# A change to a kernel

A Trainium2 kernel in Tile for eight cores. Each change is traced through the code before it is run; then its result is given, and at the end why.

## The inputs

From the reference program:

~~~python
kernel_name = 'mk_decoder_postln_d1_seqx_r8_4e7def'
~~~

The reference program's inputs, by name, type and shape, before any split over the cores:

~~~text
x: bfloat16 [128, 64, 128]
ctx_1024: bfloat16 [128, 64, 128]
L0_attn_Wq: bfloat16 [128, 128]
L0_attn_bq: bfloat16 [128]
L0_attn_Wk: bfloat16 [128, 128]
L0_attn_bk: bfloat16 [128]
L0_attn_Wv: bfloat16 [128, 128]
L0_attn_bv: bfloat16 [128]
L0_attn_Wg: bfloat16 [128, 128]
L0_attn_bg: bfloat16 [128]
L0_attn_Wo: bfloat16 [128, 128]
L0_attn_bo: bfloat16 [128]
L0_attn_gamma: bfloat16 [128]
L0_attn_beta: bfloat16 [128]
L0_xattn_wq_w: bfloat16 [128, 128]
L0_xattn_wq_b: bfloat16 [128]
L0_xattn_wk_w: bfloat16 [128, 128]
L0_xattn_wk_b: bfloat16 [128]
L0_xattn_wv_w: bfloat16 [128, 128]
L0_xattn_wv_b: bfloat16 [128]
L0_xattn_wo_w: bfloat16 [128, 128]
L0_xattn_wo_b: bfloat16 [128]
L0_ffn_w_qkv: bfloat16 [128, 384]
L0_ffn_w_o: bfloat16 [128, 128]
L0_ffn_g1: bfloat16 [128]
L0_ffn_b1: bfloat16 [128]
L0_ffn_wg: bfloat16 [128, 8]
L0_ffn_w1: bfloat16 [8, 128, 512]
L0_ffn_bb1: bfloat16 [8, 512]
L0_ffn_w2: bfloat16 [8, 512, 128]
L0_ffn_bb2: bfloat16 [8, 128]
L0_ffn_g2: bfloat16 [128]
L0_ffn_b2: bfloat16 [128]
~~~

## The kernel

This version passes the check below.

~~~python
import math
import ml_dtypes
import numpy as np
from concourse import mybir
BF = mybir.dt.bfloat16
F32 = mybir.dt.float32
ACTF = mybir.ActivationFunctionType
ALU = mybir.AluOpType
AX = mybir.AxisListType
NT = 1024
RS8 = 1.0 / math.sqrt(8.0)
NS = 4
W = NT // NS
NB = 16 // NS
NTI = 8 // NS
NG = 4 // NS
OFFS = [0, 5, 10, 15]
LNEXP = "natural_log_exp_and_others"
GELU = "gelu_apprx_tanh_and_others"
def input_shard_spec():
    ax = ("core_a", "core_b", "hbm")
    return {"x": (ax, None, None), "ctx_1024": (ax, None, None)}
def tables():
    p = np.arange(128)
    q = np.arange(64)
    ident = np.eye(128)
    cen = np.eye(128) - 1.0 / 128
    ones = np.full((128, 128), 1.0 / 128)
    one1 = np.ones((128, 64))
    cmask = (q[None, :] >= (p % 64)[:, None]).astype(np.float64)
    cb = np.concatenate([ident, cen, ones, one1, cmask], axis=1).astype(ml_dtypes.bfloat16)
    maskj = ((p[:, None] % 32) // 8 == np.arange(4)[None, :]).astype(np.float64)
    d = q[None, :] - (p % 64)[:, None]
    ret = np.where(d >= 0, np.power(0.99, np.maximum(d, 0)) * RS8, 0.0)
    eps = np.full((128, 1), 1e-5)
    cf = np.concatenate([maskj, ret, eps], axis=1).astype(np.float32)
    return cb, cf
def kernel(tc, ins, outs):
    nc = tc.nc
    cb_np, cf_np = tables()
    cb_d = nc.inline_tensor(cb_np, name="cb_tab")
    cf_d = nc.inline_tensor(cf_np, name="cf_tab")
    V, S, T, G, SP = nc.vector, nc.scalar, nc.tensor, nc.gpsimd, nc.sync
    with (
        tc.sbuf_pool(name="const", bufs=1) as cp,
        tc.sbuf_pool(name="act", bufs=1) as ap_,
        tc.sbuf_pool(name="work", bufs=2) as wp,
    ):
        def after(inst, earlier):
            for e in earlier:
                tc.add_manual_dep(inst, e.name, mybir.DependencyInfo(mybir.DependencyClass.NoSync, mybir.DependencyReason.DATA), reason="order")
        acts = []
        def table(name):
            i = S.preload_act_table_set(name)
            after(getattr(i, "ins", i), acts)
            acts.clear()
            return getattr(i, "ins", i)
        def actq(**kw):
            i = S.activation(**kw)
            acts.append(getattr(i, "ins", i))
            return acts[-1]
        S.preload_act_table_set("sigmoid_and_others")
        xin = ap_.tile([128, 8, 128], BF, name="xin")
        cin = ap_.tile([128, 8, 128], BF, name="cin")
        cb = cp.tile([128, cb_np.shape[1]], BF, name="cb")
        cf = cp.tile([128, cf_np.shape[1]], F32, name="cf")
        xv = ins["x"].rearrange("b s d -> (b s) d").rearrange("(t p) d -> p t d", p=128)
        cv = ins["ctx_1024"].rearrange("b s d -> (b s) d").rearrange("(t p) d -> p t d", p=128)
        def wload(eng, key, shape=None, src=None, name=None):
            a = ins[key]
            t = cp.tile(shape or list(a.shape), BF, name=name or key)
            eng.dma_start(out=t[:], in_=src if src is not None else a[:, :])
            return t
        vec1 = ["L0_attn_bv", "L0_attn_bg", "L0_attn_bk", "L0_attn_bq", "L0_attn_gamma", "L0_attn_beta", "L0_attn_bo"]
        vec2 = ["L0_xattn_wq_b", "L0_xattn_wk_b", "L0_xattn_wv_b", "L0_xattn_wo_b", "L0_ffn_g1", "L0_ffn_b1"]
        rows1 = cp.tile([32, 128], BF, name="rows1")
        rows2 = cp.tile([32, 128], BF, name="rows2")
        SP.dma_start(out=xin[:, 0:4, :], in_=xv[:, 0:4, :])
        S.dma_start(out=cb[:], in_=cb_d[:, :])
        SP.dma_start(out=xin[:, 4:8, :], in_=xv[:, 4:8, :])
        wk = wload(S, "L0_attn_Wk")
        wq = wload(SP, "L0_attn_Wq")
        S.dma_start(out=cf[:], in_=cf_d[:, :])
        wv = wload(SP, "L0_attn_Wv")
        wg = wload(S, "L0_attn_Wg")
        for i, v in enumerate(vec1):
            G.dma_start(out=rows1[i:i + 1, :], in_=ins[v].rearrange("(o d) -> o d", o=1))
        x_wk = wload(SP, "L0_xattn_wk_w")
        x_wv = wload(SP, "L0_xattn_wv_w")
        SP.dma_start(out=cin[:], in_=cv)
        wo = wload(SP, "L0_attn_Wo")
        x_wq = wload(SP, "L0_xattn_wq_w")
        x_wo = wload(SP, "L0_xattn_wo_w")
        for i, v in enumerate(vec2):
            G.dma_start(out=rows2[i:i + 1, :], in_=ins[v].rearrange("(o d) -> o d", o=1))
        f_qkv = wload(SP, "L0_ffn_w_qkv")
        f_wo = wload(SP, "L0_ffn_w_o")
        f_wg = wload(SP, "L0_ffn_wg")
        f_bb2 = wload(SP, "L0_ffn_bb2")
        f_bb1 = wload(SP, "L0_ffn_bb1")
        w1 = wload(SP, "L0_ffn_w1", [128, 8, 512], ins["L0_ffn_w1"].rearrange("e d f -> d e f"))
        w2 = wload(SP, "L0_ffn_w2", [128, 8, 4, 128], ins["L0_ffn_w2"].rearrange("e (p c) d -> p e c d", c=4))
        g2b = cp.tile([128, 128], BF, name="g2b")
        b2b = cp.tile([128, 128], BF, name="b2b")
        for t, k in ((g2b, "L0_ffn_g2"), (b2b, "L0_ffn_b2")):
            SP.dma_start(out=t[:], in_=ins[k][:].partition_broadcast(128))
        ID = cb[:, 0:128]
        CEN = cb[:, 128:256]
        ONE = cb[:, 256:384]
        ONE1 = cb[0:1, 384:448]
        MSK = cb[:, 448:512]
        MJ = [cf[:, j:j + 1] for j in range(4)]
        RET = cf[:, 4:68]
        EPS = cf[:, 68:69]
        vx1 = ap_.tile([128, 16, 8, 32], BF, name="vx1")
        vx2 = ap_.tile([128, 16, 8, 18], BF, name="vx2")
        vx3 = ap_.tile([128, 16, 8, 18], BF, name="vx3")
        V.memset(vx1[:], 0.0)
        for v in (vx2, vx3):
            V.memset(v[:], 0.0)
            for h2 in range(2):
                G.memset(v[64 * h2:64 * h2 + 64, :, :, 9 * h2 + 8:9 * h2 + 9], 1.0)
        mhalf = cp.tile([128, 8], F32, name="mhalf")
        V.memset(mhalf[:], -0.5)
        psum = tc.psum_pool(name="psA", bufs=3)
        pp = psum.__enter__()
        def mi(n=512, dt=F32):
            return pp.tile([128, n], dt, name="mi", tag="mi", bufs=3)
        def zct():
            return pp.tile([128, W], F32, name="zc", tag="zc", bufs=2)
        def sc():
            return pp.tile([128, 512], F32, name="sc", tag="sc", bufs=3)
        def big(name):
            return ap_.tile([128, NT], BF, name=name)
        xT, cT, qT, kT, k2T, oT, x1T, x2T, gT, nT, hT = [
            big(n) for n in ("xT", "cT", "qT", "kT", "k2T", "oT", "x1T", "x2T", "gT", "nT", "hT")]
        qm = ap_.tile([128, 4, NT], BF, name="qm")
        pT = ap_.tile([128, 8, NT], BF, name="pT")
        osb = ap_.tile([128, 8, 128], BF, name="osb")
        rall = ap_.tile([128, 8, 32], F32, name="rall")
        cols1 = cp.tile([128, 32], F32, name="cols1")
        cols2 = cp.tile([128, 32], F32, name="cols2")
        colsb = cp.tile([128, 2, 32], BF, name="colsb")
        bb1c = cp.tile([128, 4, 8], F32, name="bb1c")
        cbias = cp.tile([128, 2], F32, name="cbias")
        woc = cp.tile([128, 128], BF, name="woc")
        fwoc = cp.tile([128, 128], BF, name="fwoc")
        xw = {n: cp.tile([128, 128], BF, name="xw" + n) for n in "qkvo"}
        def col(v):
            if v in vec1:
                i = vec1.index(v)
                return cols1[:, i:i + 1]
            i = vec2.index(v)
            return cols2[:, i:i + 1]
        def colb(v):
            if v in vec1:
                i = vec1.index(v)
                return colsb[:, 0, i:i + 1]
            i = vec2.index(v)
            return colsb[:, 1, i:i + 1]
        def hs(st):
            return slice(st * W, st * W + W)
        def h5(hf):
            return slice(hf * 512, hf * 512 + 512)
        def transpose_in(src, dst, st, ev):
            pt = mi(1024, BF)
            for t in range(NTI):
                T.transpose(pt[:, t * 128:(t + 1) * 128], src[:, st * NTI + t, :], ID)
            ev(dst[:, hs(st)], pt[:, 0:W])
        def vcopy(o, i):
            V.tensor_copy(out=o, in_=i)
        def scopy(o, i):
            S.activation(out=o, in_=i, func=ACTF.Copy)
        def proj(lhsT, rhsT, st):
            pt = mi()
            T.matmul(pt[:, 0:W], lhsT=lhsT, rhs=rhsT[:, hs(st)], start=True, stop=True)
            return pt[:, 0:W]
        def vadd(dst, pt, st, bias):
            if bias is None:
                V.tensor_copy(out=dst[:, hs(st)], in_=pt)
            else:
                V.tensor_scalar(out=dst[:, hs(st)], in0=pt, scalar1=bias, scalar2=None, op0=ALU.add)
        def qmask(st):
            for j in range(4):
                V.tensor_scalar(out=qm[:, j, hs(st)], in0=qT[:, hs(st)], scalar1=MJ[j], scalar2=None, op0=ALU.mult)
        def vproj(srcT, wvt, st, brow=None):
            pt = mi()
            pv = pt[:, 0:W].rearrange("p (b x) -> p b x", b=NB)
            wr = wvt.rearrange("p (a h e) -> p a h e", h=2, e=8)
            if brow is not None:
                br = brow.rearrange("p (a h e) -> p a h e", h=2, e=8)
                for h2 in range(2):
                    T.matmul(pv[64 * h2:64 * h2 + 64].rearrange("p b (a e) -> p b a e", e=8), lhsT=ONE1,
                             rhs=br[:, :, h2, :].unsqueeze(1).to_broadcast([1, NB, 8, 8]),
                             start=True, stop=False, tile_position=(0, 64 * h2))
            for h2 in range(2):
                for bi in range(NB):
                    b = st * NB + bi
                    T.matmul(pv[64 * h2:64 * h2 + 64, bi, :], lhsT=srcT[:, b * 64:b * 64 + 64],
                             rhs=wr[:, :, h2, :], start=brow is None, stop=brow is None or bi == NB - 1, tile_position=(0, 64 * h2))
            return pt[:, 0:W]
        def vevac(pt, vx, st, w, engs):
            pv = pt.rearrange("p (b a e) -> p b a e", b=NB, a=8)
            for h2 in range(2):
                r = slice(64 * h2, 64 * h2 + 64)
                engs[h2](vx[r, st * NB:st * NB + NB, :, h2 * w:h2 * w + 8], pv[r])
        def scores(kT_, g4, g):
            pt = sc()
            r = slice(32 * g, 32 * g + 32)
            pv = pt[:].rearrange("p (jj b q) -> p jj b q", jj=2, b=4)
            for bi in range(4):
                b = g4 * 4 + bi
                cs = slice(b * 64, b * 64 + 64)
                for h2 in range(2):
                    T.matmul(pv[64 * h2:64 * h2 + 64, :, bi, :], lhsT=kT_[r, cs], rhs=qm[r, h2::2, cs],
                             start=True, stop=True, tile_position=(32 * g, 64 * h2))
            return pt
        def pdst(g4, g):
            return pT[:, 2 * g:2 * g + 2, g4 * 256:(g4 + 1) * 256]
        def ln_tail(zc, bias, dst, st):
            sq = wp.tile([128, W], BF, name=f"sq{st}")
            if bias is None:
                S.activation(out=sq[:], in_=zc[:], func=ACTF.Square)
            else:
                S.activation(out=sq[:], in_=zc[:], func=ACTF.Square, bias=bias)
            yield
            pv = mi()
            T.matmul(pv[:, 0:W], lhsT=ONE, rhs=sq[:], start=True, stop=True)
            lnv = wp.tile([128, W], F32, name=f"lnv{st}")
            S.activation(out=lnv[:], in_=pv[:, 0:W], func=ACTF.Ln, bias=EPS)
            yield
            rs = wp.tile([128, W], F32, name=f"rs{st}")
            S.activation(out=rs[:], in_=lnv[:], func=ACTF.Exp, scale=-0.5)
            yield
            if bias is None:
                V.tensor_tensor(out=dst[:, hs(st)], in0=zc[:], in1=rs[:], op=ALU.mult)
            else:
                V.scalar_tensor_tensor(out=dst[:, hs(st)], in0=zc[:], scalar=bias, in1=rs[:], op0=ALU.add, op1=ALU.mult)
            yield
        def prep1():
            pr = mi(1024, BF)
            T.transpose(pr[:, 0:len(vec1)], rows1[0:len(vec1), :], ID[0:len(vec1), 0:len(vec1)])
            V.tensor_copy(out=cols1[:, 0:len(vec1)], in_=pr[:, 0:len(vec1)])
            V.tensor_copy(out=colsb[:, 0, 0:len(vec1)], in_=pr[:, 0:len(vec1)])
        def prep_k():
            for nm, src in (("k", x_wk), ("v", x_wv)):
                pt = mi()
                T.matmul(pt[:, 0:128], lhsT=src[:], rhs=ID, start=True, stop=True)
                S.activation(out=xw[nm][:], in_=pt[:, 0:128], func=ACTF.Copy)
            pr = mi(1024, BF)
            T.transpose(pr[:, 0:len(vec2)], rows2[0:len(vec2), :], ID[0:len(vec2), 0:len(vec2)])
            V.tensor_copy(out=cols2[:, 0:len(vec2)], in_=pr[:, 0:len(vec2)])
            V.tensor_copy(out=colsb[:, 1, 0:len(vec2)], in_=pr[:, 0:len(vec2)])
        def center(src, dst):
            sm = cp.tile([128, 1], F32, name="sm", tag="sm", bufs=2)
            V.tensor_reduce(out=sm[:], in_=src[:], axis=AX.X, op=ALU.add)
            V.tensor_scalar(out=sm[:], in0=sm[:], scalar1=1.0 / 128, scalar2=None, op0=ALU.mult)
            V.tensor_scalar(out=dst[:], in0=src[:], scalar1=sm[:], scalar2=None, op0=ALU.subtract)
        def prep_o():
            center(wo, woc)
            pt = mi()
            T.matmul(pt[:, 0:1], lhsT=CEN, rhs=colb("L0_attn_bo"), start=True, stop=True)
            V.tensor_copy(out=cbias[:, 0:1], in_=pt[:, 0:1])
        def prep_q():
            pt = mi()
            T.matmul(pt[:, 0:128], lhsT=x_wq[:], rhs=ID, start=True, stop=True)
            S.activation(out=xw["q"][:], in_=pt[:, 0:128], func=ACTF.Copy)
            pt = mi()
            T.matmul(pt[:, 0:128], lhsT=x_wo[:], rhs=CEN, start=True, stop=True)
            S.activation(out=xw["o"][:], in_=pt[:, 0:128], func=ACTF.Copy)
            pt = mi()
            T.matmul(pt[:, 0:1], lhsT=CEN, rhs=colb("L0_xattn_wo_b"), start=True, stop=False)
            T.matmul(pt[:, 0:1], lhsT=xw["o"][:], rhs=colb("L0_xattn_wv_b"), start=False, stop=True)
            V.tensor_copy(out=cbias[:, 1:2], in_=pt[:, 0:1])
        def prep_f():
            center(f_wo, fwoc)
            pr = mi(1024, BF)
            for c in range(4):
                T.transpose(pr[:, c * 8:c * 8 + 8], f_bb1[0:8, c::4], ID[0:8, 0:8])
            V.tensor_copy(out=bb1c[:], in_=pr[:, 0:32].rearrange("p (c e) -> p c e", c=4))
        def stage_gate(st):
            pt = proj(wg[:], xT, st)
            actq(out=gT[:, hs(st)], in_=pt, func=ACTF.Sigmoid, bias=col("L0_attn_bg"))
        def ctx_kv(st):
            transpose_in(cin, cT, st, vcopy)
            pt = proj(xw["k"][:], cT, st)
            vadd(k2T, pt, st, col("L0_xattn_wk_b"))
            yield
            vevac(vproj(cT, xw["v"][:], st), vx2, st, 9, (scopy, vcopy))
            yield
        def softmax_pv(vx, st, rbase):
            for tp in range(NTI // 2):
                po = mi()
                pov = po[:, 0:288].rearrange("p (t a w) -> p t a w", t=2, a=8)
                for ti in range(2):
                    t = st * NTI + tp * 2 + ti
                    for bb in range(2):
                        b = 2 * t + bb
                        for pr_ in range(8):
                            T.matmul(pov[64 * bb:64 * bb + 64, ti, pr_, :], lhsT=pT[:, pr_, b * 64:b * 64 + 64],
                                     rhs=vx[:, b, pr_, :], start=True, stop=True, tile_position=(0, 64 * bb))
                pw = po[:, 0:288].rearrange("p (x w) -> p x w", w=9)
                t0 = st * NTI + tp * 2
                r = rall[:, rbase + t0 // 2, :]
                V.reciprocal(out=r, in_=pw[:, :, 8])
                V.tensor_tensor(out=osb[:, t0:t0 + 2, :].rearrange("p t (h e) -> p (t h) e", e=8),
                                in0=pw[:, :, 0:8], in1=r.unsqueeze(2).to_broadcast([128, 32, 8]), op=ALU.mult)
                yield
            pt = mi(1024, BF)
            for ti in range(NTI):
                T.transpose(pt[:, ti * 128:(ti + 1) * 128], osb[:, st * NTI + ti, :], ID)
            V.tensor_copy(out=oT[:, hs(st)], in_=pt[:, 0:W])
            yield
        def attn_softmax(kT_, vx, st, rbase, causal):
            for g4 in range(st * NG, st * NG + NG):
                for g in range(4):
                    pt = scores(kT_, g4, g)
                    S.activation(out=pdst(g4, g), in_=pt[:].rearrange("p (x n) -> p x n", x=2), func=ACTF.Exp, scale=RS8)
                    if causal:
                        o = pdst(g4, g).rearrange("p x (b q) -> p x b q", q=64)
                        V.tensor_tensor(out=o, in0=o, in1=MSK.unsqueeze(1).unsqueeze(1).to_broadcast([128, 2, 4, 64]), op=ALU.mult)
                    yield
            yield from softmax_pv(vx, st, rbase)
        def stream(st):
            vadd(kT, proj(wk[:], xT, st), st, col("L0_attn_bk"))
            vadd(qT, proj(wq[:], xT, st), st, col("L0_attn_bq"))
            yield
            qmask(st)
            vevac(vproj(xT, wv[:], st, rows1[0:1, :]), vx1, st, 8, (scopy, scopy))
            yield
            for g4 in range(st * NG, st * NG + NG):
                for g in range(4):
                    pt = scores(kT, g4, g)
                    o = pdst(g4, g).rearrange("p x (b q) -> p x b q", q=64)
                    mk = RET.unsqueeze(1).unsqueeze(1).to_broadcast([128, 2, 4, 64])
                    if g == 1:
                        tmp = wp.tile([128, 512], BF, name=f"sraw{st}")
                        S.activation(out=tmp[:], in_=pt[:], func=ACTF.Copy)
                        G.tensor_tensor(out=o, in0=tmp[:].rearrange("p (x b q) -> p x b q", x=2, b=4), in1=mk, op=ALU.mult)
                    else:
                        V.tensor_tensor(out=o, in0=pt[:].rearrange("p (x b q) -> p x b q", x=2, b=4), in1=mk, op=ALU.mult)
                    yield
            po = mi()
            vf = vx1[:].rearrange("p b (a r) w -> p b a (r w)", r=2)
            for bi in range(NB):
                b = st * NB + bi
                for par in range(2):
                    for a in range(4):
                        T.matmul(po[32 * a:32 * a + 32, bi * 64:bi * 64 + 64], lhsT=vf[:, b, a, 16 * par:16 * par + 32],
                                 rhs=pT[:, 2 * a + par, b * 64:b * 64 + 64], start=(par == 0), stop=(par == 1),
                                 tile_position=(0, 32 * a))
            S.activation(out=oT[:, hs(st)], in_=po[:, 0:W], func=ACTF.Copy)
            yield
            zc = zct()
            T.matmul(zc[:], lhsT=CEN, rhs=oT[:, hs(st)], start=True, stop=True)
            yield from ln_tail(zc, None, nT, st)
            V.tensor_scalar(out=nT[:, hs(st)], in0=nT[:, hs(st)], scalar1=col("L0_attn_gamma"), scalar2=col("L0_attn_beta"),
                            op0=ALU.mult, op1=ALU.add)
            V.tensor_tensor(out=nT[:, hs(st)], in0=nT[:, hs(st)], in1=gT[:, hs(st)], op=ALU.mult)
            zc = zct()
            T.matmul(zc[:], lhsT=CEN, rhs=xT[:, hs(st)], start=True, stop=False)
            T.matmul(zc[:], lhsT=woc[:], rhs=nT[:, hs(st)], start=False, stop=True)
            yield
            yield from ln_tail(zc, cbias[:, 0:1], x1T, st)
            vadd(qT, proj(xw["q"][:], x1T, st), st, col("L0_xattn_wq_b"))
            qmask(st)
            yield
            yield from attn_softmax(k2T, vx2, st, 0, False)
            zc = zct()
            T.matmul(zc[:], lhsT=CEN, rhs=x1T[:, hs(st)], start=True, stop=False)
            T.matmul(zc[:], lhsT=xw["o"][:], rhs=oT[:, hs(st)], start=False, stop=True)
            yield
            yield from ln_tail(zc, cbias[:, 1:2], x2T, st)
            vadd(kT, proj(f_qkv[:, 128:256], x2T, st), st, None)
            vadd(qT, proj(f_qkv[:, 0:128], x2T, st), st, None)
            yield
            qmask(st)
            vevac(vproj(x2T, f_qkv[:, 256:384], st), vx3, st, 9, (scopy, vcopy))
            yield
            yield from attn_softmax(kT, vx3, st, 4, True)
            zc = zct()
            T.matmul(zc[:], lhsT=CEN, rhs=x2T[:, hs(st)], start=True, stop=False)
            T.matmul(zc[:], lhsT=fwoc[:], rhs=oT[:, hs(st)], start=False, stop=True)
            yield
            yield from ln_tail(zc, None, nT, st)
            V.tensor_scalar(out=hT[:, hs(st)], in0=nT[:, hs(st)], scalar1=col("L0_ffn_g1"), scalar2=col("L0_ffn_b1"),
                            op0=ALU.mult, op1=ALU.add)
            yield
        wr_ = ap_.tile([128, 8, 8], F32, name="wr")
        wT = ap_.tile([8, 8, 128], BF, name="wT")
        def tcols(st, t):
            return slice(st * 512 + t, st * 512 + 512, 4)
        def router(st):
            pl = mi()
            plv = pl[:, 0:32].rearrange("p (t e) -> p t e", e=8)
            for t in range(4):
                T.matmul(plv[:, t, :], lhsT=hT[:, tcols(st, t)], rhs=f_wg[:], start=True, stop=True)
            lg = wp.tile([128, 4, 8], F32, name="lg")
            ex = wp.tile([128, 4, 8], F32, name="ex")
            mk = wp.tile([128, 4, 8], F32, name="mk")
            s8 = wp.tile([128, 4, 8], F32, name="s8")
            wrb = wp.tile([128, 4, 8], BF, name="wrb")
            sm = wp.tile([128, 4], F32, name="smr")
            bc = [128, 4, 8]
            V.tensor_copy(out=lg[:], in_=plv)
            for t in range(4):
                V.max(out=s8[:, t, :], in_=lg[:, t, :])
            V.tensor_tensor(out=mk[:], in0=lg[:], in1=s8[:, :, 1:2].to_broadcast(bc), op=ALU.is_ge)
            V.tensor_tensor(out=lg[:], in0=lg[:], in1=s8[:, :, 0:1].to_broadcast(bc), op=ALU.subtract)
            actq(out=ex[:], in_=lg[:], func=ACTF.Exp)
            yield
            V.tensor_tensor(out=ex[:], in0=ex[:], in1=mk[:], op=ALU.mult)
            V.tensor_reduce(out=sm[:], in_=ex[:], axis=AX.X, op=ALU.add)
            V.reciprocal(out=sm[:], in_=sm[:])
            w = wr_[:, st * 4:st * 4 + 4, :]
            V.tensor_tensor(out=w, in0=ex[:], in1=sm[:].unsqueeze(2).to_broadcast(bc), op=ALU.mult)
            V.tensor_copy(out=wrb[:], in_=w)
            pw8 = mi(1024, BF)
            for t in range(4):
                T.transpose(pw8[0:8, t * 128:(t + 1) * 128], wrb[:, t, :], ID)
            V.tensor_copy(out=wT[:, st * 4:st * 4 + 4, :], in_=pw8[0:8, 0:512].rearrange("p (t n) -> p t n", t=4))
            yield
        prep1()
        for st in range(NS):
            transpose_in(xin, xT, st, vcopy if st % 2 == 0 else scopy)
        for st in range(NS):
            stage_gate(st)
        table(LNEXP)
        def side():
            for _ in range(2 if NS == 4 else 6):
                yield
            prep_k()
            yield
            prep_o()
            yield
            yield from ctx_kv(0)
            prep_q()
            yield
            for st in range(1, NS):
                yield from ctx_kv(st)
            prep_f()
            yield
        done = set()
        def run(st):
            yield from stream(st)
            done.add(st)
            hf = st // (NS // 2)
            if all(i in done for i in range(hf * (NS // 2), (hf + 1) * (NS // 2))):
                yield from router(hf)
        gens = [(run(st), OFFS[st]) for st in range(NS)] + [(side(), 0)]
        step = 0
        live = list(gens)
        while live:
            for item in list(live):
                if step >= item[1] and next(item[0], "end") == "end":
                    live.remove(item)
            step += 1
        psum.__exit__(None, None, None)
        acc = ap_.tile([128, 8, 128], F32, name="acc")
        xb = ap_.tile([128, 8, 128], BF, name="xb")
        fin = ap_.tile([128, 8, 128], BF, name="fin")
        u = ap_.tile([128, 8, 128], F32, name="u")
        every = [ap_.tile([128, 8, 512], BF, name=f"every{i}") for i in range(2)]
        ov = outs[0].rearrange("b s d -> (b s) d").rearrange("(r h p t) d -> h p r (t d)", r=8, h=2, p=128)
        with (
            tc.psum_pool(name="psM", bufs=2, reuse_waits="tile") as pm,
            tc.psum_pool(name="psY", bufs=3, reuse_waits="tile") as py_,
            tc.psum_pool(name="psX", bufs=1, reuse_waits="tile") as px,
        ):
            tg = table(GELU)
            def base(st):
                pb = px.tile([128, 512], F32, name="pb", tag="px")
                for ti in range(4):
                    o = pb[:, ti * 128:(ti + 1) * 128]
                    T.matmul(o, lhsT=hT[:, tcols(st, ti)], rhs=ID, start=True, stop=False)
                    T.matmul(o, lhsT=wT[:, st * 4 + ti, :], rhs=f_bb2[:], start=False, stop=True)
                V.tensor_copy(out=acc[:, st * 4:st * 4 + 4, :], in_=pb[:].rearrange("p (t d) -> p t d", t=4))
            def xbase(st):
                pt = px.tile([128, 1024], BF, name="ptx", tag="px")
                for t in range(4):
                    T.transpose(pt[:, t * 128:(t + 1) * 128], x2T[:, tcols(st, t)], ID)
                V.tensor_tensor(out=xb[:, st * 4:st * 4 + 4, :], in0=pt[:, 0:512].rearrange("p (t d) -> p t d", t=4),
                                in1=b2b[:].unsqueeze(1).to_broadcast([128, 4, 128]), op=ALU.add)
            def mm1(e, c, st, h1):
                pt = pm.tile([128, 1024], F32, name="pm", tag="pm")
                halves = (0, 1) if st is None else (st,)
                for hf in halves:
                    T.matmul(pt[:, h5(hf)], lhsT=w1[:, e, c::4], rhs=hT[:, h5(hf)], start=True, stop=True)
                sl = slice(0, 1024) if st is None else h5(st)
                actq(out=h1[:, c, sl], in_=pt[:, sl], func=ACTF.Gelu_apprx_tanh, bias=bb1c[:, c, e:e + 1])
                if e == 0:
                    after(acts[-1], [tg])
            def mm2(e, t8, h1, pyt, k):
                st, t = t8 // 4, t8 % 4
                o = pyt[:, k * 128:(k + 1) * 128]
                for c in range(4):
                    T.matmul(o, lhsT=h1[:, c, tcols(st, t)], rhs=w2[:, e, c, :], start=(c == 0), stop=(c == 3))
            def comb(e, t8, pyt, k):
                V.scalar_tensor_tensor(out=acc[:, t8, :], in0=pyt[:, k * 128:(k + 1) * 128], scalar=wr_[:, t8, e:e + 1],
                                       in1=acc[:, t8, :], op0=ALU.mult, op1=ALU.add)
            def pytile():
                return py_.tile([128, 512], F32, name="py", tag="py")
            st6 = ap_.tile([128, 8, 6], F32, name="st6")
            mv = ap_.tile([128, 2, 8, 2], F32, name="mv")
            rs = ap_.tile([128, 2, 8], F32, name="rs2")
            def stats(src, i, tl):
                for t in tl:
                    V.bn_stats(out=st6[:, t, :], in_=src[:, t, :])
                for t in tl:
                    V.bn_aggr(out=mv[:, i, t, :], in_=st6[:, t, :])
            def rstd(i, tl, act):
                sl = slice(tl[0], tl[-1] + 1)
                if act:
                    after(actq(out=rs[:, i, sl], in_=mv[:, i, sl, 1], func=ACTF.Ln, bias=EPS), [tl_])
                    S.activation(out=rs[:, i, sl], in_=rs[:, i, sl], func=ACTF.Exp, scale=-0.5)
                else:
                    G.tensor_scalar(out=rs[:, i, sl], in0=mv[:, i, sl, 1], scalar1=1e-5, scalar2=None, op0=ALU.add)
                    G.tensor_tensor(out=rs[:, i, sl], in0=rs[:, i, sl], in1=mhalf[:, sl], op=ALU.pow)
            def final(tl, act):
                stats(acc, 0, tl)
                rstd(0, tl, act)
                for t in tl:
                    V.scalar_tensor_tensor(out=u[:, t, :], in0=acc[:, t, :], scalar=mv[:, 0, t, 0:1], in1=g2b[:],
                                           op0=ALU.subtract, op1=ALU.mult)
                yield
                for t in tl:
                    V.scalar_tensor_tensor(out=u[:, t, :], in0=u[:, t, :], scalar=rs[:, 0, t:t + 1], in1=xb[:, t, :],
                                           op0=ALU.mult, op1=ALU.add)
                stats(u, 1, tl)
                rstd(1, tl, act)
                yield
                for t in tl:
                    V.tensor_scalar(out=fin[:, t, :], in0=u[:, t, :], scalar1=mv[:, 1, t, 0:1], scalar2=rs[:, 1, t:t + 1],
                                    op0=ALU.subtract, op1=ALU.mult)
                yield
            def send(st):
                with tc.collective(replica_groups=[list(range(8))], shared_outs=[every[st][:]], sems=1) as cc:
                    (recv,) = cc.sems
                    cc.remote_dma_broadcast_einops(every[st][:], fin[:, st * 4:st * 4 + 4, :].rearrange("p t d -> p (t d)"),
                                                   remote_sem=recv, repeat="R p f -> S p R f")
                    cc.wait_inc(recv, 16, acquire=[every[st][:]])
                for i in range(2):
                    (SP, S)[i].dma_start(out=ov[st, :, i * 4:i * 4 + 4], in_=every[st][:, i * 4:i * 4 + 4, :])
            units = [(e, None) for e in range(6)] + [(6, 0), (7, 0), (6, 1), (7, 1)]
            prev = None
            def second(prev, c):
                if prev is None:
                    return
                e, st, h1 = prev
                if st is None:
                    if c % 2 == 0:
                        prev_py[0] = pytile()
                    for k in range(2):
                        t8 = c * 2 + k
                        kk = (c % 2) * 2 + k
                        mm2(e, t8, h1, prev_py[0], kk)
                        comb(e, t8, prev_py[0], kk)
                else:
                    if c == 0:
                        prev_py[0] = pytile()
                    mm2(e, st * 4 + c, h1, prev_py[0], c)
                    comb(e, st * 4 + c, prev_py[0], c)
            prev_py = [None]
            h1s = {}
            pend = None
            base(0)
            base(1)
            fA = None
            for ui, (e, st) in enumerate(units):
                h1 = wp.tile([128, 4, 1024], BF, name="h1", tag="h1", bufs=3)
                for c in range(4):
                    mm1(e, c, st, h1)
                    second(prev, c)
                    if fA is not None:
                        if next(fA, "done") == "done":
                            fA = None
                            send(0)
                prev = (e, st, h1)
                if ui == 1:
                    xbase(0)
                    xbase(1)
                if ui == 8:
                    fA = final([0, 1, 2, 3], False)
            tl_ = table(LNEXP)
            for c in range(4):
                second(prev, c)
                if fA is not None and next(fA, "done") == "done":
                    fA = None
                    send(0)
            for _ in final([4, 5, 6, 7], True):
                pass
            send(1)
~~~

## The check

Each version is built for the chip and then run in the instruction-level simulator with its race detector on. The run must end, and the outputs must be finite and agree with the reference within bounds. A version can fail by a data race, a semaphore race, a deadlock, NaN or inf, wrong values, a read of memory that it has not written, or a refusal by the build. The simulator fills memory that was never written with NaN and refuses most reads of bytes that still belong to an earlier tile. Tile gives a tile its slot at its first write; tiles of one tag take their slots in the order in which the code first writes them, while other ready work may be reordered; a deadlock over slots is found when the kernel is built. The race detector takes semaphore waits and drains, with what follows from them, as order. Queue order serves between TensorE's matmuls and transposes, except in the row-tile case below; on another engine it does not order a compute instruction's write after an earlier compute instruction's read, whatever the distance. It also counts as data races, when nothing orders them, two engines on one PSUM bank and 32-partition quadrant, reads included; two matmuls from different row tiles of one tiling mode into one bank and quadrant; and two Pool instructions in which different Q7 cores both read or both write the same 16 partitions, the cores being counted from each operand's start partition. A wait on an engine's compute instruction covers its earlier compute instructions. Most reads of SBUF or PSUM bytes last written under another tensor's name are refused, padding included.

## Change 1, to the kernel above

~~~diff
--- before.py
+++ after.py
@@ -9,12 +9,14 @@
 AX = mybir.AxisListType
 NT = 1024
 RS8 = 1.0 / math.sqrt(8.0)
+ET_ = mybir.EngineType
+MANUAL = {ET_.PE, ET_.Activation, ET_.DVE}
 NS = 4
 W = NT // NS
 NB = 16 // NS
 NTI = 8 // NS
 NG = 4 // NS
-OFFS = [0, 5, 10, 15]
+OFFS = [0, 3, 6, 9]
 LNEXP = "natural_log_exp_and_others"
 GELU = "gelu_apprx_tanh_and_others"
 def input_shard_spec():
@@ -126,8 +128,9 @@
         pp = psum.__enter__()
         def mi(n=512, dt=F32):
             return pp.tile([128, n], dt, name="mi", tag="mi", bufs=3)
-        def zct():
-            return pp.tile([128, W], F32, name="zc", tag="zc", bufs=2)
+        zcall = pp.tile([128, NT], F32, name="zcall", tag="zcall", bufs=1)
+        def zct(st):
+            return zcall[:, st * W:(st + 1) * W]
         def sc():
             return pp.tile([128, 512], F32, name="sc", tag="sc", bufs=3)
         def big(name):
@@ -220,9 +223,9 @@
         def ln_tail(zc, bias, dst, st):
             sq = wp.tile([128, W], BF, name=f"sq{st}")
             if bias is None:
-                S.activation(out=sq[:], in_=zc[:], func=ACTF.Square)
+                S.activation(out=sq[:], in_=zc, func=ACTF.Square)
             else:
-                S.activation(out=sq[:], in_=zc[:], func=ACTF.Square, bias=bias)
+                S.activation(out=sq[:], in_=zc, func=ACTF.Square, bias=bias)
             yield
             pv = mi()
             T.matmul(pv[:, 0:W], lhsT=ONE, rhs=sq[:], start=True, stop=True)
@@ -233,9 +236,9 @@
             S.activation(out=rs[:], in_=lnv[:], func=ACTF.Exp, scale=-0.5)
             yield
             if bias is None:
-                V.tensor_tensor(out=dst[:, hs(st)], in0=zc[:], in1=rs[:], op=ALU.mult)
+                V.tensor_tensor(out=dst[:, hs(st)], in0=zc, in1=rs[:], op=ALU.mult)
             else:
-                V.scalar_tensor_tensor(out=dst[:, hs(st)], in0=zc[:], scalar=bias, in1=rs[:], op0=ALU.add, op1=ALU.mult)
+                V.scalar_tensor_tensor(out=dst[:, hs(st)], in0=zc, scalar=bias, in1=rs[:], op0=ALU.add, op1=ALU.mult)
             yield
         def prep1():
             pr = mi(1024, BF)
@@ -351,24 +354,24 @@
                                  tile_position=(0, 32 * a))
             S.activation(out=oT[:, hs(st)], in_=po[:, 0:W], func=ACTF.Copy)
             yield
-            zc = zct()
-            T.matmul(zc[:], lhsT=CEN, rhs=oT[:, hs(st)], start=True, stop=True)
+            zc = zct(st)
+            T.matmul(zc, lhsT=CEN, rhs=oT[:, hs(st)], start=True, stop=True)
             yield from ln_tail(zc, None, nT, st)
             V.tensor_scalar(out=nT[:, hs(st)], in0=nT[:, hs(st)], scalar1=col("L0_attn_gamma"), scalar2=col("L0_attn_beta"),
                             op0=ALU.mult, op1=ALU.add)
             V.tensor_tensor(out=nT[:, hs(st)], in0=nT[:, hs(st)], in1=gT[:, hs(st)], op=ALU.mult)
-            zc = zct()
-            T.matmul(zc[:], lhsT=CEN, rhs=xT[:, hs(st)], start=True, stop=False)
-            T.matmul(zc[:], lhsT=woc[:], rhs=nT[:, hs(st)], start=False, stop=True)
+            zc = zct(st)
+            T.matmul(zc, lhsT=CEN, rhs=xT[:, hs(st)], start=True, stop=False)
+            T.matmul(zc, lhsT=woc[:], rhs=nT[:, hs(st)], start=False, stop=True)
             yield
             yield from ln_tail(zc, cbias[:, 0:1], x1T, st)
             vadd(qT, proj(xw["q"][:], x1T, st), st, col("L0_xattn_wq_b"))
             qmask(st)
             yield
             yield from attn_softmax(k2T, vx2, st, 0, False)
-            zc = zct()
-            T.matmul(zc[:], lhsT=CEN, rhs=x1T[:, hs(st)], start=True, stop=False)
-            T.matmul(zc[:], lhsT=xw["o"][:], rhs=oT[:, hs(st)], start=False, stop=True)
+            zc = zct(st)
+            T.matmul(zc, lhsT=CEN, rhs=x1T[:, hs(st)], start=True, stop=False)
+            T.matmul(zc, lhsT=xw["o"][:], rhs=oT[:, hs(st)], start=False, stop=True)
             yield
             yield from ln_tail(zc, cbias[:, 1:2], x2T, st)
             vadd(kT, proj(f_qkv[:, 128:256], x2T, st), st, None)
@@ -378,9 +381,9 @@
             vevac(vproj(x2T, f_qkv[:, 256:384], st), vx3, st, 9, (scopy, vcopy))
             yield
             yield from attn_softmax(kT, vx3, st, 4, True)
-            zc = zct()
-            T.matmul(zc[:], lhsT=CEN, rhs=x2T[:, hs(st)], start=True, stop=False)
-            T.matmul(zc[:], lhsT=fwoc[:], rhs=oT[:, hs(st)], start=False, stop=True)
+            zc = zct(st)
+            T.matmul(zc, lhsT=CEN, rhs=x2T[:, hs(st)], start=True, stop=False)
+            T.matmul(zc, lhsT=fwoc[:], rhs=oT[:, hs(st)], start=False, stop=True)
             yield
             yield from ln_tail(zc, None, nT, st)
             V.tensor_scalar(out=hT[:, hs(st)], in0=nT[:, hs(st)], scalar1=col("L0_ffn_g1"), scalar2=col("L0_ffn_b1"),
@@ -450,11 +453,12 @@
         gens = [(run(st), OFFS[st]) for st in range(NS)] + [(side(), 0)]
         step = 0
         live = list(gens)
-        while live:
-            for item in list(live):
-                if step >= item[1] and next(item[0], "end") == "end":
-                    live.remove(item)
-            step += 1
+        with tc.manual_schedule(engines=MANUAL):
+            while live:
+                for item in list(live):
+                    if step >= item[1] and next(item[0], "end") == "end":
+                        live.remove(item)
+                step += 1
         psum.__exit__(None, None, None)
         acc = ap_.tile([128, 8, 128], F32, name="acc")
         xb = ap_.tile([128, 8, 128], BF, name="xb")
~~~

### Trace

1. Hunks in order.
 - Constants: `ET_`, `MANUAL = {ET_.PE, ET_.Activation, ET_.DVE}`, and `OFFS` from [0, 5, 10, 15] to [0, 3, 6, 9].
 - PSUM: tag `zc` (two buffers of [128, 256] F32) becomes one tile `zcall` [128, 1024] F32 with bufs=1. `zct(st)` returns columns 256·st to 256·st+255.
 - `ln_tail`: `zc[:]` becomes `zc` in two Squares and two DVE multiplies.
 - `stream`: four `zct()` calls become `zct(st)`, with seven matmul outputs on the slice.
 - The driver loop is wrapped in `tc.manual_schedule(engines=MANUAL)`.

2. PSUM space. `mi` holds 3 tiles of 2 KiB (512 F32 or 1024 BF16) and `sc` holds 3 of 2 KiB. `zcall` is 1024·4 = 4096 bytes, two banks. In bytes: 6144 + 6144 + 4096 = 16384, exactly 16 KiB. The old `zc` also took two banks, since each 1 KiB tile was padded to a bank. It fits.

3. Does one matmul output cross a bank? The slices start at bytes 0, 1024, 2048 and 3072, each 1024 long. Streams 0 and 1 lie in the first bank, streams 2 and 3 in the second, and none straddles. The partitions are all 128, and the slice is a plain AP, as the outputs of `proj` already are. The operands stay legal: the DVE multiplies read one PSUM tensor (`zc`) and one SBUF tensor (`rs`).

4. Two streams now share a bank and its four quadrants. Can the `start=True` of one spoil an open accumulation of the other? The Trainium skill's page on PSUM says a `first_mm` clears the written bits, not the data, of the whole 2 KiB bank on those quadrants. An open group that loses its bits would overwrite instead of add. The groups with two matmuls read:
 `T.matmul(zc, lhsT=CEN, rhs=xT[...], start=True, stop=False)`
 `T.matmul(zc, lhsT=woc[:], rhs=nT[...], start=False, stop=True)`
 No `yield` stands between them, nor in the `x1T` and `x2T` groups. The generators switch only at yields, so no other stream's matmul is emitted between the pair. PE is in `MANUAL`, so the emitted order is the one kept on PE. MATMULs start and complete in program order. The first group, from `oT`, is a single matmul. No bits are lost inside an open group. After the group closes, another stream's `start=True` leaves its data readable.

5. Can different engines meet in the shared bank? With offsets 0 and 3, stream 0 at local call 11 (step 11) writes `zcall[:, 0:256]`. At step 11 stream 1 is at local call 8 (pv and Ln), and its `zcall[:, 256:512]` is still to be read by DVE at local 10, step 13. At step 10 stream 0's DVE multiply reads cols 0:256, while stream 1 at local 7 writes cols 256:512 on PE and reads them with Square on ACT. These are PE, ACT and DVE on one bank and quadrant. The four slices belong to one tile. Tile's bank tracking serializes any same-bank pair of two engines within a tensor, so disjoint columns still get a semaphore. Previously the streams had separate tiles in separate banks, so this edge is new and rests on that tracking, reads against reads included.

6. Do those extra edges make a cycle with the fixed orders? Each edge points from an earlier emitted instruction to a later one. PE, ACT and DVE also keep emission order. All these edges agree with one total order, so no cycle arises there. Pool contributes `G.tensor_tensor` on `sraw{st}`: it waits for an earlier ACT Copy and is awaited by the later `pT` matmuls, also forward.

7. Slots under fixed order. Every `mi` tile is written and last read before the next yield: `proj` with `vadd`, `vproj` with `vevac`, `pv` with Ln, `po` with its reciprocal and multiply. Every `sc` tile is read within its segment too. The fourth `mi` tile therefore waits only on readers emitted earlier. `zcall` has one slot and one first write, at stream 0 local 7. There is no second tile of its tag to wait for it. The `wp` tiles `sq{st}`, `lnv{st}` and `rs{st}` have two buffers and their readers come before the third use in emission. No slot deadlock.

8. Earlier offsets move reads earlier in program order; does each producer still come first? Side runs last in each step. Its calls: steps 0 and 1 idle; 2 `prep_k`; 3 `prep_o`; 4 and 5 `ctx_kv(0)`; 6 `prep_q`; 7 and 8 `ctx_kv(1)`; 9 and 10 `ctx_kv(2)`; 11 and 12 `ctx_kv(3)`; 13 `prep_f`.
 Stream local calls: 0 k and q; 1 v; 2 to 5 scores; 6 `po`; 7 to 10 first norm; 11 `woc`; 12 to 15 second norm with `cbias[:, 0:1]`; 16 `xw["q"]`; 17 to 20 scores on `k2T`; 21 `vx2`; 23 `xw["o"]`; 36 `fwoc`.
 Stream 0: `woc` at step 11 against 3, `xw["q"]` at 16 against 6, `k2T` at 17 against 4, `fwoc` at 36 against 13.
 Stream 1: `k2T` at 20 against 7. Stream 3: `k2T` at 26 against 11, `vx2` at 30 against 12. Every producer is emitted first.

9. Router. Stream 0 ends at local 42, step 42, stream 1 at step 45, so `router(0)` starts there and reads all of half 0's `hT`. Streams 2 and 3 end at 48 and 51, then `router(1)`. `lg`, `ex` and the rest have two buffers for two routers, so overlap does no harm. The router's Exp goes into `acts`, and `table(GELU)` is ordered after it as before.

10. Edges of the region. Instructions before it (`transpose_in`, `stage_gate`, `table(LNEXP)`) are emitted earlier and need nothing from it. `psum.__exit__` stays after the loop, so `zcall` has had all its readers. Is an in-place DVE chain such as `nT` safe in the region? The region fixes order; nothing printed removes Tile's semaphores. The inside of `manual_schedule` and the three enum names are not printed, and the verdict does not rest on guesses about them.

11. Weighing. The riskiest new access is PE writing one half of a `zcall` bank while ACT or DVE reads the other. It is closed by all halves being one tile, where same-bank pairs of engines are ordered. The cleared bits are closed by the unyielded matmul pairs on an ordered PE. What remains is the unseen builder call. The forecast is that the version passes.

Verdict before the run: it passes the check (chance of passing: 82 in 100).

### Result

The version passed the check.

## Why change 1 passed

A near version deadlocked:

~~~text
concourse.bass_interp.DeadlockException: Deadlock detected!
Tile zc_744 (needed by I-745, InstMatmult from kernel.py::363) is waiting for a slot of tag 'zc' (without tag= or offset=, a tile's tag is its name) of pool 'psA' (bufs=2); all of that tag's slots are held by zc_616, zc_716.
If the tiles on a line above must be live at the same time, raise bufs= for their tag or give some of them another tag.
Core 0, ins I-746, InstMatmult from kernel.py::364 deadlocked waiting for instruction I-745, InstMatmult from kernel.py::363 to start in instruction I-746
[cut]
~~~

From that version to this one (the hunks that bear on the fault; 3 others are left out):

~~~diff
--- before.py
+++ after.py
@@ -129,6 +129,7 @@
         def mi(n=512, dt=F32):
             return pp.tile([128, n], dt, name="mi", tag="mi", bufs=3)
-        def zct():
-            return pp.tile([128, W], F32, name="zc", tag="zc", bufs=2)
+        zcall = pp.tile([128, NT], F32, name="zcall", tag="zcall", bufs=1)
+        def zct(st):
+            return zcall[:, st * W:(st + 1) * W]
         def sc():
             return pp.tile([128, 512], F32, name="sc", tag="sc", bufs=3)
@@ -236,7 +237,7 @@
             yield
             if bias is None:
-                V.tensor_tensor(out=dst[:, hs(st)], in0=zc[:], in1=rs[:], op=ALU.mult)
+                V.tensor_tensor(out=dst[:, hs(st)], in0=zc, in1=rs[:], op=ALU.mult)
             else:
-                V.scalar_tensor_tensor(out=dst[:, hs(st)], in0=zc[:], scalar=bias, in1=rs[:], op0=ALU.add, op1=ALU.mult)
+                V.scalar_tensor_tensor(out=dst[:, hs(st)], in0=zc, scalar=bias, in1=rs[:], op0=ALU.add, op1=ALU.mult)
             yield
         def prep1():
@@ -354,13 +355,13 @@
             S.activation(out=oT[:, hs(st)], in_=po[:, 0:W], func=ACTF.Copy)
             yield
-            zc = zct()
-            T.matmul(zc[:], lhsT=CEN, rhs=oT[:, hs(st)], start=True, stop=True)
+            zc = zct(st)
+            T.matmul(zc, lhsT=CEN, rhs=oT[:, hs(st)], start=True, stop=True)
             yield from ln_tail(zc, None, nT, st)
             V.tensor_scalar(out=nT[:, hs(st)], in0=nT[:, hs(st)], scalar1=col("L0_attn_gamma"), scalar2=col("L0_attn_beta"),
                             op0=ALU.mult, op1=ALU.add)
             V.tensor_tensor(out=nT[:, hs(st)], in0=nT[:, hs(st)], in1=gT[:, hs(st)], op=ALU.mult)
-            zc = zct()
-            T.matmul(zc[:], lhsT=CEN, rhs=xT[:, hs(st)], start=True, stop=False)
-            T.matmul(zc[:], lhsT=woc[:], rhs=nT[:, hs(st)], start=False, stop=True)
+            zc = zct(st)
+            T.matmul(zc, lhsT=CEN, rhs=xT[:, hs(st)], start=True, stop=False)
+            T.matmul(zc, lhsT=woc[:], rhs=nT[:, hs(st)], start=False, stop=True)
             yield
             yield from ln_tail(zc, cbias[:, 0:1], x1T, st)
~~~

The weak place is the lifetime of `zc` under fixed orders and closer offsets. A stream uses its first `zc` from local call 7 to 10 and its second from 11 to 15. With `OFFS = [0, 3, 6, 9]`, at step 14 stream 0 still holds its second tile (steps 11 to 15) and stream 2 its first (13 to 16), while stream 1 reaches its second. That makes three live tiles for `bufs=2`.

The message says this: zc_744, needed by I-745, waits while zc_616 and zc_716 hold both slots. By the hunk header, lines 363 and 364 of the near version are the `xT`/`woc` matmuls of the second `zc`. The message names no stream; stream 1 follows from the count above.

Neither holder can finish. Stream 2's `pv` matmul at step 14 is emitted after I-745 on PE. Stream 0's last DVE multiply, at step 15, follows stream 3's DVE multiply of step 14, whose score matmuls also follow I-745.

`zcall` with `bufs=1` removes the wait: each stream owns columns `st * W:(st + 1) * W` of one tile. The rule, from the message, is that a tile waits for a slot while all of its tag's slots are held. The old kernel used offsets five apart and left these engines free of `manual_schedule`.

The trace in hindsight. Step 7 decided it: "There is no second tile of its tag to wait for it", which is exactly the wait that the near version's message reports. The trace did not count the old overlap of three live tiles at step 14, but the closing fact is the same. Steps 4, 6 and 7 take from the unprinted inside of `manual_schedule` that it keeps the emitted order, so step 10's clause that the verdict does not rest on guesses about it is too strong. The pass settles that the call and the enum names build. It also settles for the checker the doubt of step 5 about engines sharing a bank, and that of step 4 about cleared written bits. Neither is thereby shown on the chip.

To carry over. When streams are put under a fixed emission order or brought closer together, count the live tiles of each tag at every step. If a new tile comes up while all slots have readers emitted later, check whether those readers sit behind its writer.
